# A change to a kernel

A Trainium2 kernel in Tile for eight cores. Each change is traced through the code before it is run; then its result is given, and at the end why.

## The inputs

From the reference program:

~~~python
kernel_name = 'mk_adaln_attn_ffn_d1_seqx_r8_fb44ea'
~~~

The reference program's inputs, by name, type and shape, before any split over the cores:

~~~text
x: bfloat16 [64, 32, 512]
cond_128: bfloat16 [64, 128]
fside_S_0: bfloat16 [32]
L0_cond_W0: bfloat16 [128, 128]
L0_cond_b0: bfloat16 [128]
L0_cond_W1: bfloat16 [128, 128]
L0_cond_b1: bfloat16 [128]
L0_cond_W2: bfloat16 [128, 8]
L0_cond_b2: bfloat16 [8]
L0_cond_weight: bfloat16 [8, 32, 32, 1]
L0_cond_bias_k: bfloat16 [8, 32]
L0_attn_Wq: bfloat16 [512, 512]
L0_attn_Wkv: bfloat16 [512, 32]
L0_attn_Wo: bfloat16 [512, 512]
L0_cond2_weight: bfloat16 [32, 8, 9]
L0_cond2_c_weight: bfloat16 [32, 128]
L0_ffn_W_org: bfloat16 [512, 512]
L0_ffn_lora_down: bfloat16 [8, 512, 64]
L0_ffn_lora_up: bfloat16 [8, 64, 512]
L0_ffn_lora_keys: bfloat16 [8, 128]
L0_ffn_Wq: bfloat16 [128, 512]
~~~

## The kernel

This version passes the check below. Lines that stand in the diff are not repeated here, as marked.

~~~python
import ml_dtypes
import numpy as np
import concourse.bass as bass
from concourse import mybir
from concourse.libnrt import PhysicalAddress, logical_to_physical_core_id
from concourse.replica_groups import get_dma_mask_from_physical
BF = mybir.dt.bfloat16
FP = mybir.dt.float32
HF = mybir.dt.float16
ACTF = mybir.ActivationFunctionType
ALU = mybir.AluOpType
AX = mybir.AxisListType
ET = mybir.EngineType
def input_shard_spec():
    return {
        "x": (("core_a", "core_b", "hbm"), None, None),
        "cond_128": (("core_a", "core_b", "hbm"), None),
# ... lines 18 to 31 stand in the diff
    slopes = np.array([(2.0 ** (-0.25)) ** (i + 1) for i in range(32)], np.float32)
    q = np.arange(32)
    rel = (q[None, :] - q[:, None]).astype(np.float32)
    bias = slopes[None, :, None] * rel[:, None, :]
    bias = np.where((q[None, :] <= q[:, None])[:, None, :], bias, -1e30)
    hi = bias.astype(ml_dtypes.bfloat16)
    lo = np.where(bias > -1e29, bias - hi.astype(np.float32), 0.0)
# ... lines 39 to 53 stand in the diff
    ):
        def sbt(name, shape, dt=BF):
            return sb.tile(shape, dt, name=name, tag=name)
        def ps(t, shape=(128, 512), dt=FP):
            return pp.tile(list(shape), dt, name=f"w{t}", tag=f"w{t}", bufs=2)
        def ps2(t):
            return pp.tile([128, 1024], FP, name=f"S{t}", tag=f"S{t}", bufs=1)
        def bc(ap, dim, n):
            a = ap.unsqueeze(dim)
# ... lines 63 to 182 stand in the diff
                    cs_ = slice(c * 128, (c + 1) * 128)
                    t_.matmul(pcT[:, cs_], lhsT=x[t][:, cs_], rhs=aggT[t][:].rearrange("p b o -> p (b o)"),
# ... lines 185 to 191 stand in the diff
                pkv = ps(t)
                for c in range(4):
                    t_.matmul(pkv[:, 0:128], lhsT=WkR[:, c, :], rhs=cT[:, c, :],
# ... lines 195 to 206 stand in the diff
                pq = ps(t)
                for n in range(4):
                    for c in range(4):
                        t_.matmul(pq[:, n * 128:(n + 1) * 128], lhsT=Wq[:, c, n * 128:(n + 1) * 128],
# ... lines 211 to 272 stand in the diff
                for c in range(4):
                    t_.matmul(px[:], lhsT=oT[:, c, :], rhs=Wo[:, c, :], start=(c == 0), stop=(c == 3))
                v.tensor_tensor(xp[t][:, 4:516], px[:], x[t][:], ALU.add)
            def stage_conv(t):
                yT = sbt(f"yT{t}", [128, 4, 128])
                py = ps2(t)
                for c in range(4):
                    for tt in range(-1, 9):
                        for r in range(2):
                            rs = slice(64 * r, 64 * r + 64)
                            o = py[:, 512 * r + 66 * c:512 * r + 66 * c + 66]
                            if tt < 0:
                                t_.matmul(o, lhsT=ones[rs, :], rhs=dctx[t][rs, :], start=True, stop=False)
                            else:
                                t_.matmul(o, lhsT=xp[t][rs, c + tt:c + tt + 509:4], rhs=Wc[rs, tt, :],
                                          start=False, stop=(tt == 8))
                for r in range(2):
                    pv = py[:, 512 * r:512 * r + 264].rearrange("p (c n) -> p c n", c=4)
                    v.tensor_copy(ysr[t][:, :, 2 * r:2 * r + 2, 0], pv[:, :, 64:66])
                    s.copy(yT[:, :, 64 * r:64 * r + 64], pv[:, :, 0:64])
                st[t]["yT"] = yT
            def stage_router(t):
                pl = ps(t)
                for c in range(4):
                    t_.matmul(pl[:, 0:8], lhsT=ysr[t][:, c].rearrange("p b o -> p (b o)"), rhs=G[:, c, :],
                              start=(c == 0), stop=(c == 3))
                rm = sbt(f"rm{t}", [128, 1], FP)
                v.tensor_reduce(rm[:], pl[:, 0:8], AX.X, ALU.max, negate=True)
                re = sbt(f"re{t}", [128, 8], FP)
                rsum = sbt(f"rsum{t}", [128, 1], FP)
                s.activation(re[:], pl[:, 0:8], ACTF.Exp, bias=rm[:], accum_out=rsum[:])
                rr = sbt(f"rr{t}", [128, 1], FP)
                v.reciprocal(rr[:], rsum[:])
                co = sbt(f"co{t}", [128, 8, 64])
                v.tensor_scalar(co[:], bc(re[:], 2, 64), rr[:], None, ALU.mult)
                st[t]["co"] = co
            def stage_h(t):
                yT = st[t]["yT"]
                ph = ps(t)
                for n in range(4):
                    for c in range(4):
                        t_.matmul(ph[:, n * 128:(n + 1) * 128],
                                  lhsT=downc[:, c, n * 128:(n + 1) * 128], rhs=yT[:, c, :],
                                  start=(c == 0), stop=(c == 3))
                st[t]["ph"] = ph
            def stage_hs(t):
                ph, co = st[t]["ph"], st[t]["co"]
                pC = ps(t)
                for c in range(4):
                    t_.matmul(pC[:, 4 * c:4 * c + 4], lhsT=co[:, 2 * c:2 * c + 2, :].rearrange("p e r -> p (e r)"),
                              rhs=ident[:, 0:128:32], start=True, stop=True)
                Cc = sbt(f"Cc{t}", [128, 16], FP)
                v.tensor_copy(Cc[:], pC[:, 0:16])
                hs = sbt(f"hs{t}", [128, 4, 128])
                v.tensor_tensor(hs[:].rearrange("p c (b n) -> p (c b) n", b=4),
                                ph[:].rearrange("p (cb n) -> p cb n", n=32), bc(Cc[:], 2, 32), ALU.mult)
                st[t]["hs"] = hs
            def stage_base(t):
                yT = st[t]["yT"]
                po = ps2(t)
                for c in range(4):
                    t_.matmul(po[:, 0:512], lhsT=yT[:, c, :], rhs=WoT[:, c, :], start=(c == 0), stop=False)
# ... lines 335 to 423 stand in the diff
            stage_base(0)
# ... lines 425 to 439 stand in the diff
~~~

## The check

Each version is built for the chip and then run in the instruction-level simulator with its race detector on. The run must end, and the outputs must be finite and agree with the reference within bounds. A version can fail by a data race, a semaphore race, a deadlock, NaN or inf, wrong values, a read of memory that it has not written, or a refusal by the build. The simulator fills memory that was never written with NaN and refuses most reads of bytes that still belong to an earlier tile. Tile gives a tile its slot at its first write; tiles of one tag take their slots in the order in which the code first writes them, while other ready work may be reordered; a deadlock over slots is found when the kernel is built.

## Change 1, to the kernel above

~~~diff
--- before.py
+++ after.py
@@ -18,14 +18,13 @@
     }
 def _const_tables():
     p = np.arange(128)
-    a = np.zeros((128, 338), np.float32)
+    a = np.zeros((128, 270), np.float32)
     a[:, 0:128] = np.eye(128)
-    a[:, 128:192] = (p[:, None] // 32) == (np.arange(64)[None, :] // 16)
-    a[:, 192:196] = (p[:, None] // 32) == np.arange(4)[None, :]
-    a[:, 196:204] = 0.25 * ((p[:, None] // 16) == np.arange(8)[None, :])
-    a[:, 204:208] = ((p[:, None] % 32) // 8) == np.arange(4)[None, :]
-    a[:, 208:210] = ((p[:, None] // 32) % 2) == np.arange(2)[None, :]
-    a[:, 210:338] = (p[:, None] % 32) == (p[None, :] % 32)
+    a[:, 128:132] = (p[:, None] // 32) == np.arange(4)[None, :]
+    a[:, 132:136] = 0.25 * (((p[:, None] // 16) % 4) == np.arange(4)[None, :])
+    a[:, 136:140] = ((p[:, None] % 32) // 8) == np.arange(4)[None, :]
+    a[:, 140:142] = ((p[:, None] // 32) % 2) == np.arange(2)[None, :]
+    a[:, 142:270] = (p[:, None] % 32) == (p[None, :] % 32)
     sel = np.zeros((8, 256), np.float32)
     for t in range(2):
         sel[:, 128 * t:128 + 128 * t] = np.arange(8)[:, None] == (4 * t + p[None, :] // 32)
@@ -39,15 +38,35 @@
     b = np.zeros((64, 1024), np.float32)
     b[0:32, 0:1024] = hi.astype(np.float32).reshape(32, 1024)
     b[32:64, 0:1024] = lo.reshape(32, 1024)
-    return tuple(z.astype(ml_dtypes.bfloat16) for z in (a, b, sel))
+    def split3(z):
+        r = []
+        for _ in range(3):
+            w = z.astype(ml_dtypes.bfloat16).astype(np.float32)
+            r.append(w)
+            z = z - w
+        return np.stack(r)
+    c = np.zeros((70, 1152), np.float32)
+    for gq in range(8):
+        h = 4 * gq + p // 32
+        k = p % 32
+        sl = slice(128 * gq, 128 * gq + 128)
+        c[0:16, sl] = np.arange(16)[:, None] == (h % 16)[None, :]
+        c[32:64, sl] = q[:, None] == k[None, :]
+        c[64:67, sl] = split3((slopes[h] * k).astype(np.float32))
+        c[67:70, sl] = split3(-slopes[h])
+    c[32:64, 1024:] = np.where(q[:, None] > (p % 32)[None, :], -1e30, 0.0)
+    c[64:67, 1024:] = 1.0
+    c[67:70, 1024:] = (p % 32)[None, :]
+    return tuple(z.astype(ml_dtypes.bfloat16) for z in (a, b, sel, c))
 def kernel(tc, ins, outs):
     nc = tc.nc
     v, s, g, t_, y_ = nc.vector, nc.scalar, nc.gpsimd, nc.tensor, nc.sync
     out = outs[0]
-    ta, tb, ts = _const_tables()
+    ta, tb, ts, tl = _const_tables()
     ca_d = nc.inline_tensor(ta, name="const_a")
     cs_d = nc.inline_tensor(ts, name="const_s")
     cb_d = nc.inline_tensor(tb, name="const_b")
+    cl_d = nc.inline_tensor(tl, name="const_l")
     with (
         tc.tile_pool(name="sb", bufs=1) as sb,
         tc.tile_pool(name="psum", bufs=1, space=bass.MemoryType.PSUM) as pp,
@@ -63,120 +82,133 @@
             sh = list(a.shape)
             sh[dim] = n
             return a.broadcast_to(sh)
-        recv = [sbt(f"recv{t}", [128, 8, 512]) for t in range(2)]
-        osb = [sbt(f"osb{t}", [128, 512]) for t in range(2)]
-        condT_b, cond = sbt("condTb", [128, 8]), sbt("cond", [8, 128])
-        W0b, W1b = sbt("W0b", [128, 128]), sbt("W1b", [128, 128])
-        W0, W1, W2 = sbt("W0", [128, 128], FP), sbt("W1", [128, 128], FP), sbt("W2", [128, 8], FP)
-        b0, b1, b2 = sbt("b0", [128, 1], FP), sbt("b1", [128, 1], FP), sbt("b2", [128, 8], FP)
-        ca, cb, csel = sbt("ca", [128, 338]), sbt("cb", [64, 1024]), sbt("csel", [8, 256])
+        recv = [sbt("recv0", [128, 8, 512])] + [sbt(f"recv1{k}", [128, 8, 256]) for k in range(2)]
+        osb = [sbt("osb0", [128, 512])] + [sbt(f"osb1{k}", [128, 256]) for k in range(2)]
+        condT, cond = sbt("condT", [128, 8]), sbt("cond", [8, 128])
+        W0, W1b, W2b = sbt("W0", [128, 128]), sbt("W1b", [128, 128]), sbt("W2b", [128, 8])
+        W1, W2 = sbt("W1", [128, 128], FP), sbt("W2", [128, 8], FP)
+        b0, b1, b2 = sbt("b0", [1, 128]), sbt("b1", [1, 128]), sbt("b2", [1, 8])
+        ca, cb, csel = sbt("ca", [128, 270]), sbt("cb", [64, 1024]), sbt("csel", [8, 256])
+        cl = sbt("cl", [70, 1152])
         p32 = sbt("p32", [32, 465])
         x = [sbt(f"x{t}", [128, 512]) for t in range(2)]
         Wq, Wkv, Wo = sbt("Wq", [128, 4, 512]), sbt("Wkv", [128, 4, 32]), sbt("Wo", [128, 4, 512])
         Worg, down, up = sbt("Worg", [128, 4, 512]), sbt("down", [128, 8, 4, 64]), sbt("up", [128, 4, 512])
         Wqf, keys = sbt("Wqf", [128, 512]), sbt("keys", [8, 128])
+        ones = sbt("ones", [128, 128])
+        xp = [sbt(f"xp{t}", [128, 520]) for t in range(2)]
+        ysr = [sbt(f"ysr{t}", [128, 4, 4, 32]) for t in range(2)]
         xr = ins["x"].rearrange("(t b) s h -> t (b s) h", t=2)
-        y_.dma_start(out=condT_b[:], in_=ins["cond_128"].rearrange("b d -> d b"))
-        y_.dma_start(out=W0b[:], in_=ins["L0_cond_W0"][:, :])
+        dum = sbt("dum", [128, 1], FP)
+        v.memset(dum[:], 0.0)
+        v.memset(ones[:], 1.0)
+        s.activation(dum[:], dum[:], ACTF.Gelu)
+        y_.dma_start(out=condT[:], in_=ins["cond_128"].rearrange("b d -> d b"))
+        y_.dma_start(out=W0[:], in_=ins["L0_cond_W0"][:, :])
+        y_.dma_start(out=b0[:], in_=ins["L0_cond_b0"][:].unsqueeze(0))
         y_.dma_start(out=W1b[:], in_=ins["L0_cond_W1"][:, :])
-        s.dma_start(out=p32[:, 0:256].rearrange("o (k i) -> o k i", k=8),
-                    in_=ins["L0_cond_weight"].rearrange("k o i one -> o k (i one)"))
-        s.dma_start(out=p32[:, 256:264], in_=ins["L0_cond_bias_k"].rearrange("k o -> o k"))
-        g.dma_start(out=b0[:], in_=ins["L0_cond_b0"][:].unsqueeze(1))
-        g.dma_start(out=W2[:], in_=ins["L0_cond_W2"][:, :])
-        g.dma_start(out=b1[:], in_=ins["L0_cond_b1"][:].unsqueeze(1))
-        g.dma_start(out=b2[:], in_=ins["L0_cond_b2"][:].partition_broadcast(128))
+        y_.dma_start(out=b1[:], in_=ins["L0_cond_b1"][:].unsqueeze(0))
+        g.dma_start(out=W2b[:], in_=ins["L0_cond_W2"][:, :])
+        g.dma_start(out=b2[:], in_=ins["L0_cond_b2"][:].unsqueeze(0))
+        g.dma_start(out=p32[:, 256:264], in_=ins["L0_cond_bias_k"].rearrange("k o -> o k"))
+        y_.dma_start(out=p32[:, 0:256].rearrange("o (k i) -> o k i", k=8),
+                     in_=ins["L0_cond_weight"].rearrange("k o i one -> o k (i one)"))
         y_.dma_start(out=ca[:], in_=ca_d[:, :])
         y_.dma_start(out=x[0][:], in_=xr[0])
         y_.dma_start(out=Wkv[:], in_=ins["L0_attn_Wkv"].rearrange("(c p) n -> p c n", p=128))
+        y_.dma_start(out=x[1][:], in_=xr[1])
+        y_.dma_start(out=cb[:], in_=cb_d[:, :])
         y_.dma_start(out=Wq[:], in_=ins["L0_attn_Wq"].rearrange("(c p) n -> p c n", p=128))
-        y_.dma_start(out=x[1][:], in_=xr[1])
         g.dma_start(out=p32[:, 264:336], in_=ins["L0_cond2_weight"].rearrange("o i t -> o (i t)"))
         g.dma_start(out=p32[:, 336:464], in_=ins["L0_cond2_c_weight"][:, :])
         g.dma_start(out=p32[:, 464:465], in_=ins["fside_S_0"][:].unsqueeze(1))
-        y_.dma_start(out=cb[:], in_=cb_d[:, :])
+        g.dma_start(out=cl[:], in_=cl_d[:, :])
+        y_.dma_start(out=Worg[:], in_=ins["L0_ffn_W_org"].rearrange("(c p) n -> p c n", p=128))
         g.dma_start(out=cond[:], in_=ins["cond_128"][:, :])
         g.dma_start(out=csel[:], in_=cs_d[:, :])
         g.dma_start(out=keys[:], in_=ins["L0_ffn_lora_keys"][:, :])
         y_.dma_start(out=Wo[:], in_=ins["L0_attn_Wo"].rearrange("(c p) n -> p c n", p=128))
-        y_.dma_start(out=Worg[:], in_=ins["L0_ffn_W_org"].rearrange("(c p) n -> p c n", p=128))
+        y_.dma_start(out=Wqf[:], in_=ins["L0_ffn_Wq"][:, :])
         y_.dma_start(out=down[:].rearrange("p e c r -> p e (c r)"),
                      in_=ins["L0_ffn_lora_down"].rearrange("e (p c) r -> p e (c r)", c=4))
         y_.dma_start(out=up[:], in_=ins["L0_ffn_lora_up"].rearrange("(ch e) r o -> (e r) ch o", e=2))
-        y_.dma_start(out=Wqf[:], in_=ins["L0_ffn_Wq"][:, :])
         ident = ca[:, 0:128]
-        onesblk = ca[:, 128:192]
-        m4, m8, mg, m2 = ca[:, 192:196], ca[:, 196:204], ca[:, 204:208], ca[:, 208:210]
-        ind = ca[:, 210:338]
-        ones = sbt("ones", [128, 128])
-        g.memset(ones[:], 1.0)
-        xp = [sbt(f"xp{t}", [128, 520]) for t in range(2)]
-        ysr = [sbt(f"ysr{t}", [128, 4, 4, 32]) for t in range(2)]
-        for t in range(2):
-            g.memset(xp[t][:, 0:4], 0.0)
-            g.memset(xp[t][:, 516:520], 0.0)
-            g.memset(ysr[t][:], 0.0)
-        with tc.collective(replica_groups=[list(range(8))], shared_outs=[r[:] for r in recv], sems=2) as cc:
-            condT = sbt("condT", [128, 8], FP)
-            v.tensor_copy(condT[:], condT_b[:])
-            v.tensor_copy(W0[:], W0b[:])
+        m4, m8, mg, m2 = ca[:, 128:132], ca[:, 132:136], ca[:, 136:140], ca[:, 140:142]
+        ind = ca[:, 142:270]
+        with tc.collective(replica_groups=[list(range(8))], shared_outs=[r[:] for r in recv], sems=3) as cc:
+            p1 = ps(0)
+            t_.matmul(p1[:, 0:8], lhsT=W0[:], rhs=condT[:], start=True, stop=False)
+            t_.matmul(p1[:, 0:8], lhsT=b0[:], rhs=ones[0:1, 0:8], start=False, stop=True)
+            h1 = sbt("h1", [128, 8], FP)
+            s.activation(h1[:], p1[:, 0:8], ACTF.Gelu)
             v.tensor_copy(W1[:], W1b[:])
-            p1 = ps(0)
-            t_.matmul(p1[:, 0:8], lhsT=W0[:], rhs=condT[:], start=True, stop=True)
-            h1 = sbt("h1", [128, 8], FP)
-            s.activation(h1[:], p1[:, 0:8], ACTF.Gelu, bias=b0[:])
+            v.tensor_copy(W2[:], W2b[:])
             p2 = ps(1)
-            t_.matmul(p2[:, 0:8], lhsT=W1[:], rhs=h1[:], start=True, stop=True)
+            t_.matmul(p2[:, 0:8], lhsT=W1[:], rhs=h1[:], start=True, stop=False)
+            t_.matmul(p2[:, 0:8], lhsT=b1[:], rhs=ones[0:1, 0:8], start=False, stop=True)
             h2r = sbt("h2r", [128, 8, 32], FP)
-            s.activation(h2r[:], bc(p2[:, 0:8], 2, 32), ACTF.Gelu, bias=b1[:])
+            s.activation(h2r[:], bc(p2[:, 0:8], 2, 32), ACTF.Gelu)
+            s.activation(dum[:], dum[:], ACTF.Exp)
             p3 = ps(0)
             for t in range(2):
                 t_.matmul(p3[:, 8 * t:8 * t + 8],
                           lhsT=h2r[:, 4 * t:4 * t + 4, :].rearrange("p b o -> p (b o)"), rhs=W2[:],
-                          start=True, stop=True)
-            lg = sbt("lg", [128, 2, 8], FP)
-            v.tensor_tensor(lg[:], p3[:, 0:16].rearrange("p (t k) -> p t k", t=2), bc(b2[:], 1, 2), ALU.add)
-            lm = sbt("lm", [128, 2], FP)
-            v.tensor_reduce(lm[:], lg[:], AX.X, ALU.max)
-            v.tensor_tensor(lg[:], lg[:], bc(lm[:], 2, 8), ALU.subtract)
-            att = sbt("att", [128, 2, 8], FP)
-            s.activation(att[:], lg[:], ACTF.Exp)
-            ls = sbt("ls", [128, 2], FP)
-            v.tensor_reduce(ls[:], att[:], AX.X, ALU.add)
-            lr = sbt("lr", [128, 2], FP)
-            v.reciprocal(lr[:], ls[:])
-            v.tensor_tensor(att[:], att[:], bc(lr[:], 2, 8), ALU.mult)
+                          start=True, stop=False)
+                t_.matmul(p3[:, 8 * t:8 * t + 8], lhsT=ones[0:1, :], rhs=b2[:], start=False, stop=True)
             prep = ps(1)
             t_.matmul(prep[:, 0:264], lhsT=ind[0:32], rhs=p32[:, 0:264], start=True, stop=True)
+            lm = sbt("lm", [128, 2], FP)
+            v.tensor_reduce(lm[:], p3[:, 0:16].rearrange("p (t k) -> p t k", t=2), AX.X, ALU.max, negate=True)
+            att = sbt("att", [128, 2, 8], FP)
+            ls = sbt("ls", [128, 2], FP)
+            for t in range(2):
+                s.activation(att[:, t, :], p3[:, 8 * t:8 * t + 8], ACTF.Exp, bias=lm[:, t:t + 1],
+                             accum_out=ls[:, t:t + 1])
             prm = sbt("prm", [128, 264])
             v.tensor_copy(prm[:], prep[:, 0:264])
-            aggT, dagb = [], []
+            lr = sbt("lr", [128, 2], FP)
+            aggT, dagb, tmps = [], [], []
+            for t, e in ((0, v), (1, g)):
+                tmp = sbt(f"aggtmp{t}", [128, 8, 33], FP)
+                e.tensor_tensor(tmp[:, :, 0:32], prm[:, 0:256].rearrange("p (k i) -> p k i", k=8),
+                                bc(att[:, t, :], 2, 32), ALU.mult)
+                e.tensor_tensor(tmp[:, :, 32], prm[:, 256:264], att[:, t, :], ALU.mult)
+                tmps.append(tmp)
             for t in range(2):
-                tmp = sbt(f"aggtmp{t}", [128, 8, 33], FP)
-                v.tensor_tensor(tmp[:, :, 0:32], prm[:, 0:256].rearrange("p (k i) -> p k i", k=8),
-                                bc(att[:, t, :], 2, 32), ALU.mult)
-                v.tensor_tensor(tmp[:, :, 32], prm[:, 256:264], att[:, t, :], ALU.mult)
                 agg = sbt(f"agg{t}", [128, 33], FP)
-                v.tensor_reduce(agg[:], tmp[:].rearrange("p k i -> p i k"), AX.X, ALU.add)
+                v.tensor_reduce(agg[:], tmps[t][:].rearrange("p k i -> p i k"), AX.X, ALU.add)
+                if t == 0:
+                    v.reciprocal(lr[:], ls[:])
+                v.tensor_scalar(agg[:], agg[:], lr[:, t:t + 1], None, ALU.mult)
                 agt = sbt(f"agt{t}", [128, 32], FP)
                 v.transpose(agt[:], agg[:, 0:32])
                 ab = sbt(f"aggT{t}", [128, 4, 32], HF)
                 v.tensor_tensor(ab[:], bc(agt[:], 1, 4), bc(m4, 2, 32), ALU.mult)
                 aggT.append(ab)
                 db = sbt(f"dagb{t}", [128, 128], HF)
-                v.tensor_scalar(db[:], ident, agg[:, 32:33], None, ALU.mult)
+                s.activation(db[:], ident, ACTF.Copy, scale=agg[:, 32:33])
                 dagb.append(db)
             WkR = sbt("WkR", [128, 4, 128])
             for c in range(4):
                 g.tensor_copy(WkR[:, c, :].rearrange("p (h d) -> p h d", h=8), bc(Wkv[:, c, 0:16], 1, 8))
-            S = []
+            Rm = [[sbt(f"Rm{t}{j}", [70, 128]) for j in range(2)] for t in range(2)]
+            Vb = [sbt(f"Vb{t}", [128, 4, 68]) for t in range(2)]
             for t in range(2):
+                g.tensor_copy(Vb[t][:, :, 64:68], bc(m4, 1, 4))
+                for j in range(2):
+                    g.tensor_copy(Rm[t][j][:], cl[:, 1024:1152])
+            for t in range(2):
+                g.memset(xp[t][:, 0:4], 0.0)
+                g.memset(xp[t][:, 516:520], 0.0)
+                g.memset(ysr[t][:], 0.0)
+            S = [None, None]
+            st = [dict(), dict()]
+            def stage_sb(t):
                 sp = ps2(t)
                 for hf in range(2):
                     t_.matmul(sp[:, hf * 512:(hf + 1) * 512], lhsT=ind[0:64],
                               rhs=cb[:, hf * 512:(hf + 1) * 512], start=True, stop=False)
-                S.append(sp)
-            st = [dict(), dict()]
+                S[t] = sp
             def stage_a(t):
                 pcT = ps(t)
                 for c in range(4):
@@ -185,7 +217,8 @@
                               start=True, stop=False)
                     t_.matmul(pcT[:, cs_], lhsT=ones[:], rhs=dagb[t][:], start=False, stop=True)
                 cT = sbt(f"cT{t}", [128, 4, 128], HF)
-                s.copy(cT[:].rearrange("p c n -> p (c n)"), pcT[:])
+                s.copy(cT[:, 0:2].rearrange("p c n -> p (c n)"), pcT[:, 0:256])
+                v.tensor_copy(cT[:, 2:4].rearrange("p c n -> p (c n)"), pcT[:, 256:512])
                 st[t]["cT"] = cT
             def stage_kv(t):
                 cT = st[t]["cT"]
@@ -195,12 +228,11 @@
                               start=(c == 0), stop=(c == 3))
                 for c in range(4):
                     t_.matmul(pkv[:, 128:144], lhsT=cT[:, c, :], rhs=Wkv[:, c, 16:32], start=(c == 0), stop=(c == 3))
-                kR = sbt(f"kR{t}", [128, 128], HF)
-                v.tensor_copy(kR[:], pkv[:, 0:128])
+                Kb = sbt(f"Kb{t}", [128, 4, 4, 32], HF)
+                v.tensor_tensor(Kb[:], bc(pkv[:, 0:128].rearrange("p (b k) -> p b k", b=4), 2, 4),
+                                bc(bc(m8, 1, 4), 3, 32), ALU.mult)
                 Ve = sbt(f"Ve{t}", [128, 4, 16], HF)
                 v.tensor_tensor(Ve[:], bc(pkv[:, 128:144], 1, 4), bc(m4, 2, 16), ALU.mult)
-                Kb = sbt(f"Kb{t}", [128, 8, 128], HF)
-                g.tensor_tensor(Kb[:], bc(kR[:], 1, 8), bc(m8, 2, 128), ALU.mult)
                 st[t].update(Ve=Ve, Kb=Kb)
             def stage_q(t):
                 cT = st[t]["cT"]
@@ -211,62 +243,80 @@
                                   rhs=cT[:, c, :], start=(c == 0), stop=(c == 3))
                 qT = sbt(f"qT{t}", [128, 4, 128], HF)
                 s.copy(qT[:].rearrange("p c n -> p (c n)"), pq[:])
+                st[t].update(qT=qT)
+            def stage_v(t):
                 pv = ps(t)
                 t_.matmul(pv[:, 0:64], lhsT=ind, rhs=st[t]["Ve"][:].rearrange("p b d -> p (b d)"), start=True, stop=True)
-                Vb = sbt(f"Vb{t}", [128, 4, 4, 16])
-                v.tensor_tensor(Vb[:], bc(pv[:, 0:64].rearrange("p (b d) -> p b d", b=4), 2, 4),
+                v.tensor_tensor(Vb[t][:, :, 0:64].rearrange("p b (h d) -> p b h d", h=4),
+                                bc(pv[:, 0:64].rearrange("p (b d) -> p b d", b=4), 2, 4),
                                 bc(bc(m4, 1, 4), 3, 16), ALU.mult)
-                st[t].update(qT=qT, Vb=Vb)
             def stage_s(t):
                 qT, Kb = st[t]["qT"], st[t]["Kb"]
-                for n in range(4):
+                for n0 in range(4):
+                    for hf in range(2):
+                        n = (n0 + 2 * hf) % 4
+                        for b in range(4):
+                            o = n * 256 + hf * 128
+                            t_.matmul(S[t][32 * b:32 * b + 32, o:o + 128],
+                                      lhsT=qT[64 * hf:64 * hf + 64, n, 32 * b:32 * b + 32],
+                                      rhs=Kb[64 * hf:64 * hf + 64, b].rearrange("p h k -> p (h k)"),
+                                      start=False, stop=True, skip_group_check=True)
+            def stage_stq(t):
+                qT, Kb = st[t]["qT"], st[t]["Kb"]
+                ST = [ps(t), ps(t)]
+                for b in range(4):
+                    for j0 in range(2):
+                        for hf in range(2):
+                            j = (j0 + hf) % 2
+                            o = ST[j][:].rearrange("p (n f q) -> p n f q", n=2, f=2)
+                            t_.matmul(o[:, :, hf, 32 * b:32 * b + 32],
+                                      lhsT=Kb[64 * hf:64 * hf + 64, b].rearrange("p h k -> p (h k)"),
+                                      rhs=qT[64 * hf:64 * hf + 64, 2 * j:2 * j + 2, 32 * b:32 * b + 32],
+                                      start=True, stop=False, skip_group_check=True)
+                st[t]["ST"] = ST
+                st[t]["AT"] = [sbt(f"AT{t}{j}", [128, 4, 128]) for j in range(2)]
+            def stage_max(t, j):
+                mx = sbt(f"mx{t}{j}", [128, 16])
+                s3 = S[t][:].rearrange("p (h k) -> p h k", h=32)
+                with nc.allow_low_precision("row max rounded to bf16"):
+                    v.tensor_reduce(mx[:], s3[:, 16 * j:16 * j + 16], AX.X, ALU.max, negate=True)
+                st[t][f"mx{j}"] = mx
+            def stage_mt(t, j):
+                mx = st[t][f"mx{j}"]
+                pm = S[t][:, 512 * j:512 * j + 64].bitcast(BF)
+                t_.transpose(pm[0:16, 0:128], mx[:], ident)
+                s.copy(Rm[t][j][0:16, :], pm[0:16, 0:128])
+            def stage_exp(t, j):
+                ST, AT = st[t]["ST"][j], st[t]["AT"][j]
+                for k in range(4):
+                    gq = 4 * j + k
+                    t_.matmul(ST[:, 128 * k:128 * k + 128], lhsT=cl[:, 128 * gq:128 * gq + 128], rhs=Rm[t][j][:],
+                              start=False, stop=True, skip_group_check=True)
+                s.activation(AT[:].rearrange("p g n -> p (g n)"), ST[:], ACTF.Exp)
+            def stage_av(t, j):
+                AT = st[t]["AT"][j]
+                if j == 0:
+                    st[t]["pO"] = ps2(t)
+                    st[t]["oT"] = sbt(f"oT{t}", [128, 4, 128])
+                pO = st[t]["pO"]
+                for k in range(4):
                     for b in range(4):
-                        t_.matmul(S[t][32 * b:32 * b + 32, n * 256:(n + 1) * 256],
-                                  lhsT=qT[:, n, 32 * b:32 * b + 32], rhs=Kb[:, :, 32 * b:32 * b + 32],
-                                  start=False, stop=(n % 2 == 1))
-                mx = sbt(f"mx{t}", [128, 32])
-                s3 = S[t][:].rearrange("p (h k) -> p h k", h=32)
-                for hf in range(2):
-                    with nc.allow_low_precision("row max rounded to bf16"):
-                        v.tensor_reduce(mx[:, 16 * hf:16 * hf + 16], s3[:, 16 * hf:16 * hf + 16], AX.X, ALU.max, negate=True)
-                st[t]["mx"] = mx
-            def stage_exp(t):
-                mx = st[t]["mx"]
-                A = sbt(f"A{t}", [128, 1024])
-                for hf in range(2):
-                    t_.matmul(S[t][:, 512 * hf:512 * hf + 512], lhsT=ident, rhs=bc(mx[:, 16 * hf:16 * hf + 16], 2, 32),
-                              start=False, stop=True, skip_group_check=True)
-                    s.activation(A[:, 512 * hf:512 * hf + 512], S[t][:, 512 * hf:512 * hf + 512], ACTF.Exp)
-                st[t]["A"] = A
-            def stage_tr(t):
-                A = st[t]["A"]
-                pa = ps(t, (128, 1024), BF)
-                AT = sbt(f"AT{t}", [128, 8, 128])
-                for hf in range(2):
-                    for gq in range(4 * hf, 4 * hf + 4):
-                        t_.transpose(pa[:, gq * 128:(gq + 1) * 128], A[:, gq * 128:(gq + 1) * 128], ident)
-                    v.tensor_copy(AT[:, 4 * hf:4 * hf + 4].rearrange("p g n -> p (g n)"), pa[:, 512 * hf:512 * hf + 512])
-                st[t]["AT"] = AT
-            def stage_av(t):
-                AT, Vb = st[t]["AT"], st[t]["Vb"]
-                pd = ps2(t)
-                pD, pO = pd[:, 0:512], pd[:, 512:1024]
-                for gq in range(8):
-                    hf, ch = gq % 2, gq // 2
-                    t_.matmul(pD[64 * hf:64 * hf + 64, ch * 128:(ch + 1) * 128], lhsT=onesblk, rhs=AT[:, gq, :],
-                              start=True, stop=True, skip_group_check=True)
-                for b in range(4):
-                    for gq in range(8):
-                        hf, ch = gq % 2, gq // 2
-                        t_.matmul(pO[64 * hf:64 * hf + 64, ch * 128 + 32 * b:ch * 128 + 32 * b + 32],
-                                  lhsT=Vb[:, b].rearrange("p h d -> p (h d)"), rhs=AT[:, gq, 32 * b:32 * b + 32],
+                        t_.matmul(pO[32 * b:32 * b + 32, 512 * j + 68 * k:512 * j + 68 * k + 68],
+                                  lhsT=AT[:, k, 32 * b:32 * b + 32], rhs=Vb[t][:, b, :],
                                   start=True, stop=True, skip_group_check=True)
-                rD = sbt(f"rD{t}", [128, 512], FP)
-                s.activation(rD[:], pD, ACTF.Ln)
-                s.activation(rD[:], rD[:], ACTF.Exp, scale=-1.0)
-                oT = sbt(f"oT{t}", [128, 4, 128])
-                v.tensor_tensor(oT[:].rearrange("p c n -> p (c n)"), pO, rD[:], ALU.mult)
-                st[t]["oT"] = oT
+                po = pO[:, 512 * j:512 * j + 272].rearrange("p (g n) -> p g n", g=4)
+                rD = sbt(f"rD{t}{j}", [128, 4, 4], FP)
+                v.reciprocal(rD[:], po[:, :, 64:68])
+                on = sbt(f"on{t}{j}", [128, 256])
+                v.tensor_tensor(on[:].rearrange("p (g h d) -> p g h d", g=4, h=4),
+                                po[:, :, 0:64].rearrange("p g (h d) -> p g h d", h=4), bc(rD[:], 3, 16), ALU.mult)
+                st[t][f"on{j}"] = on
+            def stage_ot(t, j):
+                on, oT = st[t][f"on{j}"], st[t]["oT"]
+                pt = ps(t, (128, 1024), BF)
+                for k in range(2):
+                    t_.transpose(pt[:, 128 * k:128 * k + 128], on[:, 128 * k:128 * k + 128], ident)
+                s.copy(oT[:, 2 * j:2 * j + 2].rearrange("p c n -> p (c n)"), pt[:, 0:256])
             def stage_o(t):
                 oT = st[t]["oT"]
                 px = ps(t)
@@ -335,89 +385,125 @@
                 st[t]["po"] = po
             def stage_out(t):
                 po, hs = st[t]["po"], st[t]["hs"]
-                for c in range(4):
-                    t_.matmul(po[:, 0:512], lhsT=hs[:, c, :], rhs=up[:, c, :], start=False, stop=(c == 3))
-                v.tensor_tensor(osb[t][:], po[:, 0:512], xp[t][:, 4:516], ALU.add)
+                pieces = [(0, 0, 512)] if t == 0 else [(1, 0, 256), (2, 256, 512)]
+                for k, lo_, hi_ in pieces:
+                    for c in range(4):
+                        t_.matmul(po[:, lo_:hi_], lhsT=hs[:, c, :], rhs=up[:, c, lo_:hi_], start=False, stop=(c == 3),
+                                  skip_group_check=True)
+                    v.tensor_tensor(osb[k][:], po[:, lo_:hi_], xp[t][:, 4 + lo_:4 + hi_], ALU.add)
+            def send(pieces, first):
                 for arm in tc.SwitchCoreId([ET.Pool], n=128):
                     r = arm.logical % 8
                     root = logical_to_physical_core_id(arm.logical - r, arm.pa.node_id)
                     rpa = PhysicalAddress.from_phys(root)
-                    if r != 0:
-                        cc.remote_dma(recv[t][:, r], osb[t][:], pid=rpa.pnc, routing_id=rpa.rid,
-                                      dma_engine_mask=get_dma_mask_from_physical(arm.pa.phys, root),
-                                      remote_sem=cc.sems[t])
-                    else:
-                        if t == 0:
-                            cc.wait_entry_barrier(synchronizes=[])
-                        tot = sum(
-                            bin(get_dma_mask_from_physical(
-                                logical_to_physical_core_id(arm.logical + k, arm.pa.node_id), arm.pa.phys)).count("1")
-                            for k in range(1, 8))
-                        cc.wait_inc(cc.sems[t], tot, acquire=[recv[t][:]])
-            stage_a(0)
-            stage_a(1)
-            stage_kv(0)
-            stage_q(0)
-            stage_s(0)
-            stage_kv(1)
-            stage_q(1)
-            stage_exp(0)
-            stage_s(1)
-            stage_tr(0)
-            stage_exp(1)
-            prep2 = ps(1)
-            t_.matmul(prep2[:, 0:201], lhsT=ind[0:32], rhs=p32[:, 264:465], start=True, stop=True)
-            prm2 = sbt("prm2", [128, 201])
-            s.copy(prm2[:], prep2[:, 0:201])
-            E = sbt("convE", [128, 9, 4, 8])
-            wv = prm2[:, 0:72].rearrange("p (i t) -> p t i", i=8)
-            v.tensor_tensor(E[:], bc(wv, 2, 4), bc(bc(mg, 1, 9), 3, 8), ALU.mult)
-            ETr = sbt("convET", [128, 9, 32])
-            v.transpose(ETr[:].rearrange("p t o -> p (t o)"), E[:].rearrange("p t a b -> p (t a b)"))
-            Wc = sbt("Wc", [128, 9, 66])
-            v.tensor_tensor(Wc[:, :, 0:64].rearrange("p t (b o) -> p t b o", b=2), bc(ETr[:], 2, 2),
-                            bc(bc(m2, 1, 9), 3, 32), ALU.mult)
-            wsum = sbt("wsum", [128, 9], FP)
-            v.tensor_reduce(wsum[:], ETr[:], AX.X, ALU.add)
-            v.tensor_tensor(Wc[:, :, 64:66], bc(wsum[:], 2, 2), bc(m2, 1, 9), ALU.mult)
-            dctx = []
-            for t in range(2):
+                    for k in pieces:
+                        if r != 0:
+                            cc.remote_dma(recv[k][:, r], osb[k][:], pid=rpa.pnc, routing_id=rpa.rid,
+                                          dma_engine_mask=get_dma_mask_from_physical(arm.pa.phys, root),
+                                          remote_sem=cc.sems[k])
+                        else:
+                            if first and k == pieces[0]:
+                                cc.wait_entry_barrier(synchronizes=[])
+                            tot = sum(
+                                bin(get_dma_mask_from_physical(
+                                    logical_to_physical_core_id(arm.logical + q, arm.pa.node_id), arm.pa.phys)).count("1")
+                                for q in range(1, 8))
+                            cc.wait_inc(cc.sems[k], tot, acquire=[recv[k][:]])
+            def prep_conv():
+                prep2 = ps(1)
+                t_.matmul(prep2[:, 0:201], lhsT=ind[0:32], rhs=p32[:, 264:465], start=True, stop=True)
+                prm2 = sbt("prm2", [128, 201])
+                s.copy(prm2[:], prep2[:, 0:201])
+                E = sbt("convE", [128, 9, 4, 8])
+                wv = prm2[:, 0:72].rearrange("p (i t) -> p t i", i=8)
+                g.tensor_tensor(E[:], bc(wv, 2, 4), bc(bc(mg, 1, 9), 3, 8), ALU.mult)
+                ETr = sbt("convET", [128, 9, 32])
+                v.transpose(ETr[:].rearrange("p t o -> p (t o)"), E[:].rearrange("p t a b -> p (t a b)"))
+                Wc = sbt("Wc", [128, 9, 66])
+                g.tensor_tensor(Wc[:, :, 0:64].rearrange("p t (b o) -> p t b o", b=2), bc(ETr[:], 2, 2),
+                                bc(bc(m2, 1, 9), 3, 32), ALU.mult)
+                wsum = sbt("wsum", [128, 9], FP)
+                v.tensor_reduce(wsum[:], ETr[:], AX.X, ALU.add)
+                g.tensor_tensor(Wc[:, :, 64:66], bc(wsum[:], 2, 2), bc(m2, 1, 9), ALU.mult)
+                return prm2, Wc
+            def prep_ctx(t):
                 pr = ps(t)
                 t_.matmul(pr[:, 0:128], lhsT=csel[:, 128 * t:128 * t + 128], rhs=cond[:], start=True, stop=True)
                 cj = sbt(f"cj{t}", [128, 128], FP)
                 v.tensor_tensor(cj[:], pr[:, 0:128], prm2[:, 72:200], ALU.mult)
                 cs = sbt(f"cs{t}", [128, 1], FP)
                 v.tensor_reduce(cs[:], cj[:], AX.X, ALU.add)
-                v.tensor_tensor(cs[:], cs[:], prm2[:, 200:201], ALU.add)
+                g.tensor_tensor(cs[:], cs[:], prm2[:, 200:201], ALU.add)
                 dc = sbt(f"dctx{t}", [128, 66])
                 for r in range(2):
                     rs = slice(64 * r, 64 * r + 64)
-                    v.tensor_scalar(dc[rs, 0:64], ident[rs, rs], cs[rs], None, ALU.mult)
-                v.tensor_scalar(dc[:, 64:66], m2, cs[:], None, ALU.mult)
-                dctx.append(dc)
-            pk = ps(1)
-            t_.matmul(pk[:, 0:8], lhsT=keys[:], rhs=ident[0:8, 0:8], start=True, stop=True)
-            kT = sbt("kT", [128, 8])
-            v.tensor_copy(kT[:], pk[:, 0:8])
-            pg = ps(1)
-            for c in range(4):
-                t_.matmul(pg[:, 8 * c:8 * c + 8], lhsT=Wqf[:, c::4], rhs=kT[:], start=True, stop=True)
-            G = sbt("G", [128, 4, 8])
-            v.tensor_scalar(G[:].rearrange("p c e -> p (c e)"), pg[:, 0:32], float(1.0 / (32.0 * np.sqrt(128.0))), None, ALU.mult)
+                    g.tensor_scalar(dc[rs, 0:64], ident[rs, rs], cs[rs], None, ALU.mult)
+                g.tensor_scalar(dc[:, 64:66], m2, cs[:], None, ALU.mult)
+                return dc
+            def prep_router():
+                pk = ps(1)
+                t_.matmul(pk[:, 0:8], lhsT=keys[:], rhs=ident[0:8, 0:8], start=True, stop=True)
+                kT = sbt("kT", [128, 8])
+                s.copy(kT[:], pk[:, 0:8])
+                pg = ps(1)
+                for c in range(4):
+                    t_.matmul(pg[:, 8 * c:8 * c + 8], lhsT=Wqf[:, c::4], rhs=kT[:], start=True, stop=True)
+                G = sbt("G", [128, 4, 8])
+                s.activation(G[:].rearrange("p c e -> p (c e)"), pg[:, 0:32], ACTF.Copy,
+                             scale=float(1.0 / (32.0 * np.sqrt(128.0))))
+                return G
+            WoT = sbt("WoT", [128, 4, 512])
+            def prep_wot(c, t, eng):
+                pw = ps(t, (128, 1024), BF)
+                for oc in range(4):
+                    t_.transpose(pw[:, oc * 128:(oc + 1) * 128], Worg[:, oc, c::4], ident)
+                eng(WoT[:, c, :], pw[:, 0:512])
+            stage_a(0)
+            stage_sb(0)
+            stage_a(1)
+            stage_kv(0)
+            stage_sb(1)
+            stage_q(0)
+            stage_kv(1)
+            stage_v(0)
+            stage_s(0)
+            stage_stq(0)
+            stage_q(1)
+            stage_max(0, 0)
+            stage_v(1)
+            stage_max(0, 1)
+            stage_mt(0, 0)
+            stage_s(1)
+            stage_exp(0, 0)
+            stage_mt(0, 1)
+            stage_stq(1)
+            stage_max(1, 0)
+            stage_exp(0, 1)
+            stage_max(1, 1)
+            stage_av(0, 0)
+            stage_mt(1, 0)
+            stage_av(0, 1)
+            stage_exp(1, 0)
+            stage_mt(1, 1)
+            stage_ot(0, 0)
+            stage_exp(1, 1)
+            stage_ot(0, 1)
+            prm2, Wc = prep_conv()
+            dctx = [prep_ctx(t) for t in range(2)]
+            stage_av(1, 0)
+            stage_o(0)
+            prep_wot(0, 0, v.tensor_copy)
+            stage_av(1, 1)
+            G = prep_router()
             downc = sbt("downc", [128, 4, 512])
             for c in range(4):
                 g.tensor_copy(downc[:, c, :].rearrange("p (e r) -> p e r", e=8), down[:, :, c, :])
-            WoT = sbt("WoT", [128, 4, 512])
-            for c in range(4):
-                pw = ps(c % 2, (128, 1024), BF)
-                for oc in range(4):
-                    t_.transpose(pw[:, oc * 128:(oc + 1) * 128], Worg[:, oc, c::4], ident)
-                s.copy(WoT[:, c, :], pw[:, 0:512])
-            stage_av(0)
-            stage_tr(1)
-            stage_o(0)
-            stage_av(1)
+            stage_ot(1, 0)
+            prep_wot(1, 0, s.copy)
+            stage_ot(1, 1)
             stage_conv(0)
+            prep_wot(2, 0, s.copy)
+            prep_wot(3, 0, s.copy)
             stage_o(1)
             stage_router(0)
             stage_h(0)
@@ -425,15 +511,16 @@
             stage_conv(1)
             stage_hs(0)
             stage_out(0)
+            send([0], True)
             stage_router(1)
             stage_h(1)
             stage_base(1)
             stage_hs(1)
             stage_out(1)
+            send([1, 2], False)
         o4 = out.rearrange("(r t b) s h -> t (b s) r h", r=8, t=2)
-        for t in range(2):
-            for arm in tc.SwitchCoreId([ET.SP], n=128):
-                if arm.logical % 8 == 0:
-                    y_.dma_start(out=o4[t][:, 0], in_=osb[t][:])
-                    y_.dma_start(out=o4[t][:, 1:4], in_=recv[t][:, 1:4])
-                    y_.dma_start(out=o4[t][:, 4:8], in_=recv[t][:, 4:8])
+        for arm in tc.SwitchCoreId([ET.SP], n=128):
+            if arm.logical % 8 == 0:
+                for k, t, lo_, hi_ in ((0, 0, 0, 512), (1, 1, 0, 256), (2, 1, 256, 512)):
+                    y_.dma_start(out=o4[t][:, 0, lo_:hi_], in_=osb[k][:])
+                    y_.dma_start(out=o4[t][:, 1:8, lo_:hi_], in_=recv[k][:, 1:8])
~~~

### Trace

1. Diff inventory, in order.
- `_const_tables`: `ca` shrinks to 270 columns, `m8` becomes [128,4], and a new `cl` [70,1152] appears.
- Tiles and loads: `recv`/`osb` are split into three pieces; biases become bf16 rows; `cl`, `dum`, `W2b` are new; memsets move.
- Conditioning: biases go in by K=1 matmuls, the softmax is unnormalised with `lr` applied to `agg`, and part of `aggtmp` moves to Pool.
- `Rm`, `Vb` are prefilled; `stage_sb` is split out.
- Attention: `stage_kv`, `stage_q`, `stage_v`, `stage_s`, `stage_stq`, `stage_max`, `stage_mt`, `stage_exp`, `stage_av`, `stage_ot` (tags `w{t}`, `S{t}`).
- `stage_out` and `send`: three semaphores, three pieces.
- Prep functions, call order and output DMAs.

2. Constants. `m4` is 128:132, `m8` 132:136, `mg` 136:140, `m2` 140:142, `ind` 142:270; the slices match the writes. `cl` rows 16:32 are zero, so `Rm` rows 16:32, copied from `cl[:, 1024:1152]`, are written zeros. All 70 rows of `Rm` are written before `stage_exp` reads them; rows 0:16 are overwritten by `stage_mt`.

3. Loads. Do the HWDGE loads cast? `b0` formerly went into an FP tile on `g`, while `W0b` went into a bf16 tile on `y_`. The new `b0`, `b1` tiles are bf16 like the weights already loaded on `y_`, consistent with bf16 DRAM data. `W2` is copied from `W2b` before `p3`.

4. Conditioning. `p3` runs t=0 start, then its bias matmul, then t=1 start. The second start clears bits in the bank, but group 0 has already had its last write, so its data stays. `lm` is the negated maximum, `ls` the accumulated sum, and `agg` is multiplied by `lr[:, t:t+1]` before both `agt` and `db` read it. This closes.

5. PSUM space. `w0`, `w1` have two banks each and `S0`, `S1` two banks each: 4 + 4 = 8 banks. `ST = [ps(t), ps(t)]` takes both `w{t}` slots; first writes are j=0 (hf=0), then j=1 (hf=1), the call order. For t=0, the next `ps(0)` is `stage_ot(0, 0)`, coded after both `stage_exp(0, ·)`. For t=1, the next `ps(1)` is `prep_conv`, after `stage_exp(1, 1)`. No slot cycle appears in the printed order.

6. Shapes of the scores. `Kb` is [128,4,4,32]. For hf=1, n=3, the S columns are 768+128 = 896 to 1023, heads 28 to 31, which match `qT` chunk 3 rows 64:128. In `stage_stq` the column is n*256 + hf*128 + q, so block k = 2n + hf and gq = 4j + k. `cl` uses h = 4*gq + p//32. The heads agree.

7. S accumulation. `stage_sb` starts each whole bank once over 512 columns; `stage_s` adds with `start=False`. All bits are set by the single start, so the addition holds. `stage_mt` then transposes into `S[t][:, 512*j:512*j+64]`, clearing that bank's bits, but only after `stage_max(t, j)` has read it, and nothing accumulates there afterwards.

8. ST accumulation. The writer is
`t_.matmul(o[:, :, hf, 32 * b:32 * b + 32], ... start=True, stop=False, skip_group_check=True)`.
The completing writer is in `stage_exp`:
`t_.matmul(ST[:, 128 * k:128 * k + 128], lhsT=cl[...], rhs=Rm[t][j][:], start=False, stop=True, ...)`.
Question: are the written bits of all 512 columns still set at the second matmul? The Trainium skill's PSUM page says that a starting matmul clears the bits of the whole 2 KiB bank over the quadrants it writes, not merely its own columns, and that a later non-starting matmul overwrites where a bit is clear.

9. Trips for bank ST[0]. M is 128, so all four quadrants are touched each time.
- b=0, j0=0, hf=0: clears the bank, sets columns 0:32 and 256:288.
- b=0, j0=1, hf=1: j = 2 % 2 = 0; clears the bank, sets 128:160 and 384:416. The first trip's bits are now clear.
- b=1, hf=0: clears again, sets 32:64 and 288:320.
- Last for this bank, b=3, j0=1, hf=1: clears, sets 224:256 and 480:512.
Eight starts hit the bank; only the last one's 64 columns keep their bits. For ST[1] the last start is b=3, j0=1, hf=0, leaving 96:128 and 352:384.

10. In `stage_exp`, k=0 on ST[0] writes columns 0:128. Every bit there is clear, so the q·k scores are replaced by bias, mask and minus the row maximum. For k=1, columns 128:224 are replaced and 224:256 are added to. Over the bank, 448 of 512 columns lose their scores. `skip_group_check=True` asks that these groups not be checked. `ACTF.Exp` then produces weights from position bias only. `stage_av` divides by the same unscored sums. Attention no longer depends on q·k for batches b=0..2, and for b=3 only in a quarter of the heads (gq 3 and 7 for ST[0]; the corresponding k=0 and k=2 for ST[1]).

11. Row tiles. In `stage_stq`, (hf=1, j=1) is followed by (hf=0, j=1): rows 64:128, then rows 0:64, into one bank and the same quadrants. The PSUM page warns that such writes from different row tiles can collide if they overlap in time. `stage_s` has the same at n0=1 to 2, both in bank 1. PE queue order alone does not rule out overlap. This is a possible conflict that depends on timing, and the printed text does not show whether the detector models it.

12. `stage_av`. Each matmul is a complete start/stop group on its own columns 512*j + 68*k, and nothing adds later; the last column, 512 + 272 = 784, is within 1024. `Vb` columns 64:68 are filled by Pool before use. `stage_ot` reads both `on` halves and writes `oT` fully before `stage_o`.

13. `stage_out` for t=1. Columns 0:256 finish, are read, then 256:512 receive `start=False` additions. The bits come from `stage_base`'s full-width groups; a VectorE read leaves them, and same-bank accesses are serialised.

14. `send`. Each piece k has its own `recv[k]`, `osb[k]`, `cc.sems[k]`; the root waits for the summed engine count per piece, with the entry barrier only at the first. Output slices 0, 1:8 and both column halves cover everything.

15. Forecast. The loss in steps 8 to 10 happens on every schedule, because TensorE writes land in program order and the bits are followed. It gives wrong attention. The row-tile overlap in step 11 is the second candidate, merely possible. A pass would need the scores to be small enough for their loss to stay within the bounds.

Verdict before the run: it gives wrong values (chance of passing: 21 in 100).

### Result

The version failed with a data race.

~~~text
concourse.bass_interp.WorkerRaceCondition: Worker process crashed during simulation: 1 (exit code 1), 2 (exit code 1), 3 (exit code 1), 4 (exit code 1), 5 (exit code 1), 6 (exit code 1), 7 (exit code 1), 8 (exit code 1)
Worker 1 raised bass_rust.PsumBankConflict: PSUM bank conflict (core 0): PE WRITE(S0_260) and the earlier PE WRITE(S0_260) both use PSUM bank 5, partitions 0-31, and nothing orders them: the earlier instruction is PE instruction #115 and engine PE is only synchronized with PE instructions through #87. PSUM collision: two Tensor Engine matmuls from different row tiles (stationary operands at SBUF partitions 64 and 0, tiling mode 64x32) write the same PSUM bank quadrant (partitions 0-31 and 0-31) without ordering. The PE array runs different row tiles of one tiling mode concurrently; on trn2 thi [cut]
Prior Instruction I-338 :  PE Matmult out=[dt.float32@S0_260_set+896:[[1024, 32], [1, 128]]] in=[dt.float16@Kb0_284_set+32768:[[512, 64], [1, 128]], dt.float16@qT0_308_set+33152:[[512, 64], [1, 32]]] start_tensor_calc=False stop_tensor_calc=True tile_size=(64, 32) tile_position=(64, 0) ldweights=False  layer=timed_kernel
Current Instruction I-342 :  PE Matmult out=[dt.float32@S0_260_set+512:[[1024, 32], [1, 128]]] in=[dt.float16@Kb0_284_set:[[512, 64], [1, 128]], dt.float16@qT0_308_set+256:[[512, 64], [1, 32]]] start_tensor_calc=False stop_tensor_calc=True tile_size=(64, 32) tile_position=(0, 0) ldweights=False  layer=timed_kernel
Prior Instruction Traceback:
File "kernel.py", line 469, in kernel
stage_s(0)
File "kernel.py", line 260, in stage_s
t_.matmul(S[t][32 * b:32 * b + 32, o:o + 128],
~~~

## Trying a fix

Step 11: in `stage_s`, n=3, hf=1 (896, rows 64) precedes n=2, hf=0 (512, rows 0), both bank 5; `stage_stq` repeats this. Binding each half to one bank, as `stage_conv` does, can be done with heads regrouped in `stage_q`. Steps 8 to 10 need one start per ST bank.

~~~diff
--- before.py
+++ after.py
@@ -239,7 +239,9 @@
                 pq = ps(t)
                 for n in range(4):
-                    for c in range(4):
-                        t_.matmul(pq[:, n * 128:(n + 1) * 128], lhsT=Wq[:, c, n * 128:(n + 1) * 128],
-                                  rhs=cT[:, c, :], start=(c == 0), stop=(c == 3))
+                    for hf in range(2):
+                        w = 256 * hf + 64 * n
+                        for c in range(4):
+                            t_.matmul(pq[64 * hf:64 * hf + 64, n * 128:(n + 1) * 128], lhsT=Wq[:, c, w:w + 64],
+                                      rhs=cT[:, c, :], start=(c == 0), stop=(c == 3))
                 qT = sbt(f"qT{t}", [128, 4, 128], HF)
                 s.copy(qT[:].rearrange("p c n -> p (c n)"), pq[:])
@@ -257,5 +259,5 @@
                         n = (n0 + 2 * hf) % 4
                         for b in range(4):
-                            o = n * 256 + hf * 128
+                            o = hf * 512 + n * 128
                             t_.matmul(S[t][32 * b:32 * b + 32, o:o + 128],
                                       lhsT=qT[64 * hf:64 * hf + 64, n, 32 * b:32 * b + 32],
@@ -266,12 +268,10 @@
                 ST = [ps(t), ps(t)]
                 for b in range(4):
-                    for j0 in range(2):
-                        for hf in range(2):
-                            j = (j0 + hf) % 2
-                            o = ST[j][:].rearrange("p (n f q) -> p n f q", n=2, f=2)
-                            t_.matmul(o[:, :, hf, 32 * b:32 * b + 32],
-                                      lhsT=Kb[64 * hf:64 * hf + 64, b].rearrange("p h k -> p (h k)"),
-                                      rhs=qT[64 * hf:64 * hf + 64, 2 * j:2 * j + 2, 32 * b:32 * b + 32],
-                                      start=True, stop=False, skip_group_check=True)
+                    for hf in range(2):
+                        o = ST[hf][:].rearrange("p (n q) -> p n q", n=4)
+                        t_.matmul(o[:, :, 32 * b:32 * b + 32],
+                                  lhsT=Kb[64 * hf:64 * hf + 64, b].rearrange("p h k -> p (h k)"),
+                                  rhs=qT[64 * hf:64 * hf + 64, :, 32 * b:32 * b + 32],
+                                  start=(b == 0), stop=False, skip_group_check=True)
                 st[t]["ST"] = ST
                 st[t]["AT"] = [sbt(f"AT{t}{j}", [128, 4, 128]) for j in range(2)]
~~~

Rows 0:64 now carry heads 0 to 15 and write bank 0 only; rows 64:128 carry heads 16 to 31 and write bank 1 only. Column 512*hf + 128*n is 32 times the head, so `cb`, `cl` and `oT` keep their order. One start per ST bank leaves all 512 columns set for `stage_exp`. Space is unchanged. The new column-tiled writes in `stage_q` touch disjoint partitions. The chief risk is a later fault, such as the Pool operations at partition 64 in `prep_ctx`. Chance of passing: 66 in 100.

The patched version stopped with an error in the simulator.

~~~text
concourse.bass_interp.WorkerFailure: Worker process crashed during simulation: 1 (exit code 1), 2 (exit code 1), 3 (exit code 1), 4 (exit code 1), 5 (exit code 1), 6 (exit code 1), 7 (exit code 1), 8 (exit code 1)
Worker 1 raised RuntimeError: Attempt to read from psum tensor S0_260 but that data is in the middle of an accumulation group.
(The other workers' errors are in this exception's `raised`, and on stderr.)
~~~

### A second try, on top of the first

The bank conflict is no longer reported, and a fault it hid now shows: S0_260 is read inside an open accumulation group. `stage_sb` opens one group per bank with `start=True, stop=False` and no skip flag. Every closing matmul of `stage_s` carries `skip_group_check=True`. If such a matmul still closed a group, its `stop=True` would have ended this one, so the message fits a flag that leaves the group record untouched; `stage_max` then reads an open group. The passing kernel closed each quadrant unflagged, on the last columns of each bank only. A repair can do the same: n0=3 is each bank's last trip. `stage_out` repeats the slip on the group of `stage_base`, and reads columns 0:256 before 256:512 are finished.

~~~diff
--- before.py
+++ after.py
@@ -263,5 +263,5 @@
                                       lhsT=qT[64 * hf:64 * hf + 64, n, 32 * b:32 * b + 32],
                                       rhs=Kb[64 * hf:64 * hf + 64, b].rearrange("p h k -> p (h k)"),
-                                      start=False, stop=True, skip_group_check=True)
+                                      start=False, stop=(n0 == 3))
             def stage_stq(t):
                 qT, Kb = st[t]["qT"], st[t]["Kb"]
@@ -389,6 +389,7 @@
                 for k, lo_, hi_ in pieces:
                     for c in range(4):
-                        t_.matmul(po[:, lo_:hi_], lhsT=hs[:, c, :], rhs=up[:, c, lo_:hi_], start=False, stop=(c == 3),
-                                  skip_group_check=True)
+                        t_.matmul(po[:, lo_:hi_], lhsT=hs[:, c, :], rhs=up[:, c, lo_:hi_], start=False,
+                                  stop=(c == 3 and hi_ == 512))
+                for k, lo_, hi_ in pieces:
                     v.tensor_tensor(osb[k][:], po[:, lo_:hi_], xp[t][:, 4 + lo_:4 + hi_], ALU.add)
             def send(pieces, first):
~~~

Each quadrant of both S banks now gets one unflagged stop, after all four of its writes and before `stage_max`. In `stage_out` one stop ends the whole bank before either addition reads it, and three pieces are still sent. No tile or count changes. ST is opened and completed only by flagged matmuls, as `stage_av` does for pO, though its start and stop lie in different matmuls. That, and Pool work or the sends reached for the first time, are the remaining risks. Chance of passing: 66 in 100.

The patched version passed the check.

The run confirms the two patches together, in the simulator only (not on a chip). They cure the conflict and close the groups properly. Given up is the early first half in `stage_out(1)`: columns 0:256 are added only after 256:512 are finished; the two pieces are still sent apart. Neither the `stage_out` hunk nor `start=(b == 0)` was tested alone. That a flagged stop leaves the group open is inferred; the pass agrees with it.

## Why change 1 failed

The rule, from the first message and the Trainium skill's PSUM page, is that different row tiles of one tiling mode may not write one bank quadrant without an order between them; queue order is not one. Before the change `stage_s` contracted over all 128 rows, `lhsT=qT[:, n, ...]`, so it had no such pair of row tiles.

The second rule, from the second message, is that data in PSUM may not be read while the simulator still records it in the middle of an accumulation group. Before the change the matmuls of `stage_s` and `stage_out` ended their groups without `skip_group_check=True`.

A chip could be harmed by the first fault: the page measured error 1004 at four or more fp32 columns, and 128 are written here (this kernel not run on a chip). The second is a fault of the group record; the page allows a synchronised read of a partial sum. The page also measured that the stop flag has no observable effect on hardware, so the second patch's hunk in `stage_s` quiets the check and changes nothing that a chip computes.

The trace in hindsight. Step 11 found the very place, "`stage_s` has the same at n0=1 to 2, both in bank 1", then called it "a possible conflict that depends on timing", and step 15 ranked it second. The check fails on a missing order, not on an observed overlap. `stage_s` brings no wait between the two matmuls, and the conflict is met before any output is compared.

Step 10 miscounted. With gq = 4j + k, the surviving batch-3 blocks are gq 1 and 3 in `ST[0]` and 4 and 6 in `ST[1]`, half of the heads, not a quarter. Step 7 is too wide: a transpose into `pm[0:16, 0:128]` clears only the first quadrant of the bank.

Steps 7 and 13 followed the written bits but not the group record, so the group that `stage_sb` leaves open, and the same in `stage_out`, went unseen.

The cleared bits of steps 8 to 10 follow from the PSUM page but were never tested alone. The patched version lacks that fault: it has `start=(b == 0)`, and in `stage_stq` each `ST[hf]` takes only row tile 64*hf.

To carry over. When a change splits a contraction into 64-row halves, list for each PSUM bank quadrant the stationary start rows of every writer in issue order. Two different row tiles of one tiling mode in one PSUM bank quadrant with no wait or explicit drain between them fail the check, whatever the timing. Then check that each group opened without `skip_group_check=True` is also stopped without it before the first read.
